# A change to a kernel

A Trainium2 kernel in raw Bass. Each change is traced through the code before it is run; then its result is given, and at the end why.

## The inputs

The reference program's inputs, by name, type and shape:

~~~text
L0_attn_x: float32 [8, 256, 128]
L0_attn_Wq: float32 [8, 128, 128]
L0_attn_bq: float32 [8, 128]
L0_attn_Wk: float32 [8, 128, 128]
L0_attn_bk: float32 [8, 128]
L0_attn_Wv: float32 [8, 128, 128]
L0_attn_bv: float32 [8, 128]
L0_attn_Wo: float32 [8, 128, 128]
L0_attn_bo: float32 [8, 128]
L0_attn_ln1_s: float32 [8, 128]
L0_attn_ln1_b: float32 [8, 128]
L0_attn_Wf1: float32 [8, 128, 512]
L0_attn_bf1: float32 [8, 512]
L0_attn_Wf2: float32 [8, 512, 128]
L0_attn_bf2: float32 [8, 128]
L0_attn_ln2_s: float32 [8, 128]
L0_attn_ln2_b: float32 [8, 128]
L0_ffn_router_w: float32 [128, 8]
L0_ffn_gate_w: float32 [8, 128, 128]
L0_ffn_up_w: float32 [8, 128, 128]
L0_ffn_down_w: float32 [8, 128, 128]
L0_ffn_shared_gate_w: float32 [128, 256]
L0_ffn_shared_up_w: float32 [128, 256]
L0_ffn_shared_down_w: float32 [256, 128]
L0_c: float32 [8, 128]
L0_wmod: float32 [128, 768]
~~~

## The kernel

This version passes the check below. Parts that the changes do not touch are left out, as marked.

~~~python
import math
from contextlib import ExitStack
import concourse.bass as bass
from concourse import mybir
ALU = mybir.AluOpType
ACT = mybir.ActivationFunctionType
F32 = mybir.dt.float32
BF16 = mybir.dt.bfloat16
AX_X = mybir.AxisListType.X
P = 128
NB, L, D = 8, 256, 128
LAYERS, F = 8, 512
E = 8
G = 512
CH = NB * L // G
HB = G // L
# ... lines 17 to 23 stand in the diff
                w_router, w_unit, ident_in, select_in, lower_in, out):
    with ExitStack() as ctx:
        def sb(name, shape, dt=F32):
            return ctx.enter_context(nc.sbuf_tensor(name, shape, dt))
        def sem(name):
            return ctx.enter_context(nc.semaphore(name))
        ident = sb("ident", [P, P])
        wqkv = sb("wqkv", [P, 3 * P])
        wo = sb("wo", [P, P])
        wf1 = sb("wf1", [P, F])
# ... lines 34 to 38 left out
        vbf2 = sb("vbf2", [P, 1])
        vln2 = sb("vln2", [P, 2])
        x0 = sb("x0", [P, CH, T, D])
        xs = [sb(f"xs{c}", [P, G]) for c in range(CH)]
        x2 = [sb(f"x2_{c}", [P, G]) for c in range(CH)]
        vt = [sb(f"vt{c}", [P, G]) for c in range(CH)]
        ek, eq = sb("ek", [P, G]), sb("eq", [P, G])
        mk, mq = sb("mk", [P, G]), sb("mq", [P, G])
        kk, qq, kv_full = sb("kk", [P, G]), sb("qq", [P, G]), sb("kv_full", [P, G])
        lden, dd = sb("lden", [P, G]), sb("dd", [P, G])
        rk_elu, rq_elu, kpos = sb("elu_k_fm", [P, G]), sb("elu_q_fm", [P, G]), sb("kpos", [P, HB])
        ksum, kvsum, rk = sb("ksum", [P, HB]), sb("kvsum", [P, HB]), sb("rk", [P, HB])
        ck, nck = sb("ck", [P, HB]), sb("nck", [P, HB])
        g1, y1, g2, y2 = sb("g1", [P, G]), sb("y1", [P, G]), sb("g2", [P, G]), sb("y2", [P, G])
        hid = sb("hid", [P, FJ, G])
        xh = {k: sb(f"xh{k}", [P, T, D]) for k in "IBDF"}
        st = {k: sb(f"st{k}", [P, T, 6]) for k in "IBDF"}
        dif, mn, sq, dif2, mean = ({k: sb(f"{name}{k}", [P, T]) for k in "IBDF"}
                                   for name in ("dif", "mn", "sq", "dif2", "mean"))
        ve = {k: sb(f"ve{k}", [P, T]) for k in "IBDF"}
        rs = {k: sb(f"rs{k}", [P, T]) for k in "IBDF"}
        ones = sb("ones", [P, G])
        c_eps, c_lneps, c_half = sb("c_eps", [P, 1]), sb("c_lneps", [P, 1]), sb("c_half", [P, T])
        ct, sct = sb("ct", [P, NB]), sb("sct", [P, NB])
        wmod = sb("wmod", [P, 6 * D])
        mod = sb("mod", [P, 6, NB])
        m1 = sb("m1", [P, 2, NB])
        gt = sb("gt", [P, 2, NB])
        gsg, gab = sb("gsg", [P, 2, NB]), sb("gab", [P, 2, NB])
        wr = sb("wr", [P, E])
        wu = sb("wu", [P, U, 3, P])
        sel32, sel = sb("sel32", [3 * E, E * P]), sb("sel", [3 * E, E * P], BF16)
        lower = sb("lower", [P, E * E])
        zf = sb("zf", [P, G])
        hf = [sb(f"hf{c}", [P, G]) for c in range(CH)]
        mx, lg, ex = sb("mx", [P, T]), sb("lg", [P, T, E]), sb("ex", [P, T, E])
        sm, rsm = sb("sm", [P, T]), sb("rsm", [P, T])
        cmp_gt, cmp_eq = sb("cmp_gt", [P, T, E * E]), sb("cmp_eq", [P, T, E * E])
        cmp_lo, cmp_all = sb("cmp_lo", [P, T, E * E]), sb("cmp_all", [P, T, E * E])
        rank, comb, comb2 = sb("rank", [P, T, E]), sb("comb", [P, T, E]), sb("comb2", [P, T, E])
        res1, res2 = sb("res1", [P, T, E]), sb("res2", [P, T, E])
        cs = sb("cs", [P, T, 3, E], BF16)
        identb = sb("identb", [P, P], BF16)
        cst = [sb(f"cst{c}", [3 * E, G], BF16) for c in range(CH)]
        sg = [sb(f"sg{i}", [P, G]) for i in range(2)]
        su = [sb(f"su{i}", [P, G]) for i in range(2)]
        sc = [sb(f"sc{i}", [P, G]) for i in range(2)]
        yf = sb("yf", [P, G])
        ot = [sb(f"ot{i}", [P, T, D]) for i in range(2)]
# ... lines 88 to 93 stand in the diff
        consts_set = sem("consts_set")
        silu_c, mod_mm, mod_copied, mod_done = sem("silu_c"), sem("mod_mm"), sem("mod_copied"), sem("mod_done")
        ga_parts = sem("ga_parts")
        k_mm, q_mm, v_mm = sem("k_mm"), sem("q_mm"), sem("v_mm")
        ek_ready, eq_ready = sem("ek_ready"), sem("eq_ready")
        elu_k, elu_q, kpos_ready = sem("elu_k"), sem("elu_q"), sem("kpos_ready")
        mk_ready, k_ready, mq_ready, q_ready = sem("mk_ready"), sem("k_ready"), sem("mq_ready"), sem("q_ready")
        rk_ready, kv_ready, ck_ready, nck_ready = sem("rk_ready"), sem("kv_ready"), sem("ck_ready"), sem("nck_ready")
        lden_ready, dd_ready, v_ready = sem("lden_ready"), sem("dd_ready"), sem("v_ready")
        wo_mm, g1_ready, y1_ready = sem("wo_mm"), sem("g1_ready"), sem("y1_ready")
        ff1_mm, h_ready, ff2_mm, g2_ready, y2_ready = (sem("ff1_mm"), sem("h_ready"), sem("ff2_mm"),
                                                       sem("g2_ready"), sem("y2_ready"))
        x2_ready, x_ready = sem("x2_ready"), sem("x_ready")
        to_tm = {k: sem(f"to_tm{k}") for k in "BDF"}
        bn_done = {k: sem(f"bn_done{k}") for k in "IBDF"}
        agg_done = {k: sem(f"agg_done{k}") for k in "IBDF"}
        var_ready = {k: sem(f"var_ready{k}") for k in "IBDF"}
        rstd_ready = {k: sem(f"rstd_ready{k}") for k in "IBDF"}
        normed = {k: sem(f"normed{k}") for k in "IBDF"}
        to_fm = {k: sem(f"to_fm{k}") for k in "IBDF"}
        zf_ready, x_new, hf_ready = sem("zf_ready"), sem("x_new"), sem("hf_ready")
        moe_consts, score_mm, mx_ready, lg_ready, ex_ready = (sem("moe_consts"), sem("score_mm"), sem("mx_ready"),
                                                              sem("lg_ready"), sem("ex_ready"))
        rt = sem("rt")
        cs_ready, cst_mm, cst_ready = sem("cs_ready"), sem("cst_mm"), sem("cst_ready")
        gate_mm, up_mm, bc_mm, down_mm = sem("gate_mm"), sem("up_mm"), sem("bc_mm"), sem("down_mm")
        sg_ready, su_ready, sc_ready = sem("sg_ready"), sem("su_ready"), sem("sc_ready")
        yf_ready, out_tm, ot_ready, stored = sem("yf_ready"), sem("out_tm"), sem("ot_ready"), [sem(f"stored{i}") for i in range(2)]
        x_rows = x.rearrange("(c h p j) d -> p c h j d", c=CH, h=HB, p=P)
        out_rows = out.rearrange("(c h p j) d -> p c h j d", c=CH, h=HB, p=P)
        def half(ap, h):
            return ap[:, h * L:(h + 1) * L]
        def has(n):
            return not isinstance(n, int) or 0 <= n < NI
        def wait(eng, s, value):
# ... lines 129 to 135 stand in the diff
            with eng.Fori(0, LAYERS - 1) as i:
# ... lines 137 to 144 stand in the diff
            sp.dma_start(ident[:], ident_in).then_inc(ld["const"], 16)
            for c in range(CH):
                sp.dma_start(x0[:, c, :, :].rearrange("p (h j) d -> p h j d", h=HB), x_rows[:, c]).then_inc(ld["x0"][c], 16)
            sp.dma_start(ct[:], c_t).then_inc(ld["mod"], 16)
            sp.dma_start(wmod[:], w_mod).then_inc(ld["mod"], 16)
            def layer_loads(l, first):
                if not first:
                    sp.wait_ge(v_mm, CH * l)
                sp.dma_start(wqkv[:], w_qkv[l]).then_inc(ld["wqkv"], 16)
# ... lines 154 to 194 left out
        MOE_LOADS = 16 * (3 + U)
        @block.tensor
        def _(pe):
            def transposes(out_bank, src, done):
                for j in range(T):
                    t = src[:, j, :] if len(src.shape) == 3 else src[:, j * P:(j + 1) * P]
                    mm = nc.tensor.transpose(out_bank[:, j * P:(j + 1) * P], t, ident[:])
                mm.then_inc(done, 1)
            pe.wait_ge(ld["const"], 16)
            pe.wait_ge(ld["mod"], 32)
            pe.wait_ge(silu_c, 1)
            for m in range(6):
                mm = nc.tensor.matmul(ps_y[:, m * NB:(m + 1) * NB], wmod[:, m * D:(m + 1) * D], sct[:],
                                      start=True, stop=True)
            mm.then_inc(mod_mm, 1)
# ... lines 210 to 216 stand in the diff
                    if c == 0:
                        pe.wait_ge(ld["wqkv"], 4 * a + 16)
                    if has(a - 3):
                        pe.wait_ge(h_ready, 4 * (a - 3) + 4)
                    elif has(a - 1):
                        pe.wait_ge(elu_k, a)
                    nc.tensor.matmul(ps_k[:], wqkv[:, 0:P], xs[c][:], start=True, stop=True).then_inc(k_mm, 1)
                    if has(a - 1):
                        pe.wait_ge(elu_q, a)
# ... lines 226 to 251 left out
                def ff2(j):
# ... lines 253 to 255 left out
                    mm = nc.tensor.matmul(ps_f0[:], wf2[:, j, :], hid[:, j, :], start=(j == 0), stop=(j == FJ - 1))
# ... lines 257 to 262 left out
                if has(b):
                    pe.wait_ge(v_ready, b + 1)
                    if (c - 1) % CH == 0:
                        pe.wait_ge(ld["wo"], 4 * b + 16)
                    wait(pe, x2_ready, b)
                    if isinstance(b, int) and b == 0:
                        pe.wait_ge(x_ready, CH)
                    nc.tensor.matmul(ps_b[:], wo[:], vt[(c - 1) % CH][:], start=True, stop=True).then_inc(wo_mm, 1)
# ... lines 271 to 276 stand in the diff
                    pe.wait_ge(y1_ready, b + 1)
                    transposes(ps_b, y1, to_tm["B"])
                if has(d):
                    pe.wait_ge(normed["D"], d + 1)
                    transposes(ps_d, xh["D"], to_fm["D"])
                if has(f):
# ... lines 283 to 315 stand in the diff
                if u == 0 and c:
# ... lines 317 to 351 stand in the diff
            nc.scalar.activation(sct[:], ct[:], ACT.Silu).then_inc(silu_c, 1)
            act.wait_ge(mod_done, 1)
            for c in range(CH):
                act.wait_ge(to_fm["I"], c + 1)
                for h in range(HB):
                    b = c * HB + h
                    ev = nc.scalar.activation(half(xs[c], h), half([ps_f0, ps_f1, ps_b, ps_d][c], h), ACT.Identity,
# ... lines 359 to 365 stand in the diff
                    if (c - 3) % CH == 0:
                        act.wait_ge(ld["vbf2"], 4 * d + 16)
                    nc.scalar.activation(g2[:], ps_f0[:], ACT.Gelu_apprx_tanh, bias=vbf2[:, 0:1]).then_inc(g2_ready, 1)
                if has(a) or has(b):
                    nc.scalar.preload_act_table_set(LN_SET)
                if has(b):
                    act.wait_ge(q_ready, b + 1)
                    act.wait_ge(k_ready, b + 1)
                    for h in range(HB):
                        ln = nc.scalar.activation(half(lden, h), half(qq, h), ACT.Ln,
                                                  bias=c_eps[:, 0:1], scale=ksum[:, h:h + 1])
                    ln.then_inc(lden_ready, 1)
                    act.wait_ge(lden_ready, b + 1)
                    nc.scalar.activation(dd[:], lden[:], ACT.Exp, bias=c_lneps[:, 0:1], scale=-1.0).then_inc(dd_ready, 1)
                if has(a):
                    act.wait_ge(k_mm, a + 1)
                    if c == 0:
                        act.wait_ge(ld["va"], 4 * a + 16)
                    nc.scalar.activation(ek[:], ps_k[:], ACT.Exp, bias=va[:, 0:1]).then_inc(ek_ready, 1)
                    act.wait_ge(q_mm, a + 1)
                    nc.scalar.activation(eq[:], ps_q[:], ACT.Exp, bias=va[:, 1:2]).then_inc(eq_ready, 1)
                for j in range(FJ):
                    if has(f):
                        act.wait_ge(ff1_mm, 4 * f + j + 1)
                        if j == 0 and (c - 2) % CH == 0:
                            act.wait_ge(ld["vbf1"], 4 * f + 16)
                        nc.scalar.activation(hid[:, j, :], ps_ff[j][:], ACT.Gelu_apprx_tanh,
                                             bias=vbf1[:, j:j + 1]).then_inc(h_ready, 1)
                    if j == 0 and has(b):
                        act.wait_ge(wo_mm, b + 1)
# ... lines 396 to 401 stand in the diff
                            act.wait_ge(ld["vln2"], 4 * d + 16)
# ... lines 403 to 425 stand in the diff
            nc.gpsimd.memset(c_half[:], -0.5).then_inc(consts_set, 1)
            nc.gpsimd.memset(c_eps[:], EPS_Z).then_inc(consts_set, 1)
            nc.gpsimd.memset(c_lneps[:], math.log(EPS_Z)).then_inc(consts_set, 1)
            pool.wait_ge(consts_set, 4)
            def rstd(k, n):
                pool.wait_ge(var_ready[k], n + 1)
                nc.gpsimd.tensor_tensor(rs[k][:], ve[k][:], c_half[:], ALU.pow).then_inc(rstd_ready[k], 1)
            for c in range(CH):
                rstd("I", c)
            def slot(s, c, l):
                a, b, d = s, s - 1, s - 3
                if has(d):
                    pool.wait_ge(g2_ready, d + 1)
                    nc.gpsimd.tensor_tensor(y2[:], g2[:], x2[(c - 3) % CH][:], ALU.add).then_inc(y2_ready, 1)
                    rstd("D", d)
                if has(b):
                    pool.wait_ge(g1_ready, b + 1)
                    nc.gpsimd.tensor_tensor(y1[:], g1[:], xs[(c - 1) % CH][:], ALU.add).then_inc(y1_ready, 1)
                if has(a):
                    pool.wait_ge(elu_q, a + 1)
                    nc.gpsimd.tensor_tensor(qq[:], rq_elu[:], ones[:], ALU.add).then_inc(q_ready, 1)
# ... lines 447 to 454 stand in the diff
                for j in range(T):
                    bn = nc.vector.bn_stats(st[k][:, j, :], src[:, j, :])
                bn.then_inc(bn_done[k], 1)
                dve.wait_ge(bn_done[k], n + 1)
                s_even, s_odd = st[k][:, :, 1:3], st[k][:, :, 4:6]
                nc.vector.tensor_tensor(dif[k][:], s_even[:, :, 0], s_odd[:, :, 0], ALU.subtract)
                nc.vector.tensor_tensor(mn[k][:], s_even[:, :, 0], s_odd[:, :, 0], ALU.add)
                nc.vector.scalar_tensor_tensor(out=sq[k][:], in0=s_even[:, :, 1], scalar=D * eps, in1=s_odd[:, :, 1],
                                               op0=ALU.add, op1=ALU.add).then_inc(agg_done[k], 1)
                dve.wait_ge(agg_done[k], 2 * n + 1)
                nc.vector.scalar_tensor_tensor(out=dif2[k][:], in0=dif[k][:], scalar=0.25, in1=dif[k][:],
                                               op0=ALU.mult, op1=ALU.mult)
                nc.vector.tensor_scalar(mean[k][:], mn[k][:], 0.5, None, ALU.mult).then_inc(agg_done[k], 1)
                dve.wait_ge(agg_done[k], 2 * n + 2)
                nc.vector.scalar_tensor_tensor(out=ve[k][:], in0=sq[k][:], scalar=1.0 / D, in1=dif2[k][:],
                                               op0=ALU.mult, op1=ALU.add).then_inc(var_ready[k], 1)
            def normalize(k, n, src):
                dve.wait_ge(rstd_ready[k], n + 1)
                for j in range(T):
                    ap = nc.vector.tensor_scalar(xh[k][:, j, :], src[:, j, :], mean[k][:, j:j + 1], rs[k][:, j:j + 1],
                                                 ALU.subtract, ALU.mult)
                ap.then_inc(normed[k], 1)
            def tiles(ps):
                return ps[:].rearrange("p (t d) -> p t d", t=T)
            dve.wait_ge(mod_mm, 1)
            nc.vector.tensor_copy(mod[:].rearrange("p m b -> p (m b)"), ps_y[:, 0:6 * NB]).then_inc(mod_copied, 1)
            dve.wait_ge(mod_copied, 1)
            for i, (cc, gg) in enumerate(((1, 2), (4, 5))):
                nc.vector.tensor_scalar(m1[:, i, :], mod[:, cc, :], 1.0, None, ALU.add).then_inc(ga_parts, 1)
                nc.vector.tensor_scalar(gsg[:, i, :], mod[:, gg, :], 0.0, 2.0, ALU.is_ge, ALU.mult).then_inc(ga_parts, 1)
                nc.vector.scalar_tensor_tensor(out=gab[:, i, :], in0=mod[:, gg, :], scalar=-1.0, in1=mod[:, gg, :],
                                               op0=ALU.mult, op1=ALU.max).then_inc(ga_parts, 1)
# ... lines 487 to 489 left out
            nc.vector.scalar_tensor_tensor(out=gt[:], in0=gsg[:], scalar=-1.0, in1=gab[:],
                                           op0=ALU.add, op1=ALU.mult).then_inc(mod_done, 1)
            for c in range(CH):
                dve.wait_ge(ld["x0"][c], 16)
                stats("I", c, x0[:, c], EPS_MOD)
# ... lines 495 to 501 stand in the diff
                    if (c - 2) % CH == 0:
                        dve.wait_ge(ld["vln1"], 4 * f + 16)
                    nc.vector.tensor_scalar(x2[(c - 2) % CH][:], ps_b[:], vln1[:, 0:1], vln1[:, 1:2],
                                            ALU.mult, ALU.add).then_inc(x2_ready, 1)
# ... lines 506 to 511 stand in the diff
                    for h in range(HB):
                        vv = nc.vector.tensor_scalar(half(vt[(c - 1) % CH], h), half(dd, h), nck[:, h:h + 1],
                                                     ck[:, h:h + 1], ALU.mult, ALU.add)
                    vv.then_inc(v_ready, 1)
                if has(a):
                    if c == 0:
                        dve.wait_ge(ld["va"], 16 * l + 16)
                    dve.wait_ge(ek_ready, a + 1)
                    nc.vector.tensor_scalar(mk[:], ek[:], 1.0, -1.0, ALU.min, ALU.add).then_inc(mk_ready, 1)
# ... lines 521 to 524 left out
                    normalize("D", d, tiles(ps_d))
# ... lines 526 to 540 left out
                    stats("B", b, tiles(ps_b), EPS_LN)
                if has(a):
# ... lines 543 to 547 left out
                    kv.then_inc(kv_ready, 1)
                    dve.wait_ge(kpos_ready, a + 1)
                    nc.vector.reciprocal(rk[:], kpos[:]).then_inc(rk_ready, 1)
                if has(b):
                    normalize("B", b, tiles(ps_b))
                if has(a):
                    dve.wait_ge(kv_ready, a + 1)
                    dve.wait_ge(rk_ready, a + 1)
                    nc.vector.tensor_tensor(ck[:], kvsum[:], rk[:], ALU.mult).then_inc(ck_ready, 1)
# ... lines 557 to 640 stand in the diff
    from concourse.bass_utils import run_bass_kernel_spmd
    def w(name):
        return np.asarray(inputs[name])
    def stack(*names):
        return np.ascontiguousarray(np.stack([w(n) for n in names], axis=-1))
    select = np.zeros((3, E, E, P), np.float32)
# ... lines 647 to 658 stand in the diff
        "w_o": w("L0_attn_Wo"),
        "w_f1": w("L0_attn_Wf1"),
        "w_f2": w("L0_attn_Wf2").reshape(LAYERS, FJ, P, D).transpose(0, 2, 1, 3),
        "v_a": stack("L0_attn_bk", "L0_attn_bq", "L0_attn_bv"),
        "v_bo": stack("L0_attn_bo"),
        "v_ln1": stack("L0_attn_ln1_s", "L0_attn_ln1_b"),
        "v_bf1": w("L0_attn_bf1").reshape(LAYERS, FJ, P).transpose(0, 2, 1),
# ... lines 666 to 678 left out
    result = nc.dram_tensor("out_0", (NB * L, D), F32, kind="ExternalOutput").ap()
# ... lines 680 to 682 left out
~~~

## The check

Each version is built for the chip and then run in the instruction-level simulator with its race detector on. The run must end, and the outputs must be finite and agree with the reference within bounds. A version can fail by a data race, a semaphore race, a deadlock, NaN or inf, wrong values, a read of memory that it has not written, or a refusal by the build. The simulator fills memory that was never written with NaN and refuses most reads of bytes that still belong to an earlier tile.

## Change 1, to the kernel above

~~~diff
--- before.py
+++ after.py
@@ -17,7 +17,8 @@
 T = G // P
 FJ = F // P
 NI = LAYERS * CH
-U = E + 2
+SHARED = 2
+U = SHARED + E
 EPS_LN, EPS_Z, EPS_MOD = 1e-6, 1e-6, 1e-5
 LN_SET = "natural_log_exp_and_others"
 def adaln_block(nc, x, w_qkv, w_o, w_f1, w_f2, v_a, v_bo, v_ln1, v_bf1, v_bf2, v_ln2, c_t, w_mod,
@@ -88,6 +89,7 @@
         bank = [ctx.enter_context(nc.psum_tensor(f"bank{i}", [P, G], F32)) for i in range(8)]
         ps_k, ps_q, ps_v, ps_f0, ps_f1, ps_b, ps_d, ps_y = bank
         ps_ff = [ps_f0, ps_f1, ps_y, ps_k]
+        gate_bank, up_bank = [ps_k, ps_f1], [ps_b, ps_f0]
         ld = {k: sem(f"ld_{k}") for k in ("const", "mod", "moe", "wqkv", "va", "wo", "vbo", "vln1",
                                           "wf1", "vbf1", "wf2", "vbf2", "vln2")}
         ld["x0"] = [sem(f"ld_x0_{c}") for c in range(CH)]
@@ -129,7 +131,7 @@
             if not isinstance(value, int) or value > 0:
                 eng.wait_ge(s, value)
         def routed(i):
-            return i // U * E + min(i % U, E)
+            return i // U * E + max(i % U - SHARED, 0)
         def slots(eng, one_slot):
             for s in range(CH - 1):
                 one_slot(s, s % CH, s // CH)
@@ -137,8 +139,7 @@
                 for j in range(CH):
                     s = CH - 1 + j
                     one_slot(i * CH + s, s % CH, i + s // CH)
-            for s in range(NI - 1, NI + CH - 1):
-                one_slot(s, s % CH, s // CH)
+            one_slot(NI - 1, CH - 1, LAYERS - 1)
         block = ctx.enter_context(nc.Block())
         @block.sync
         def _(sp):
@@ -210,7 +211,7 @@
             for c in range(CH):
                 pe.wait_ge(normed["I"], c + 1)
                 transposes([ps_f0, ps_f1, ps_b, ps_d][c], xh["I"], to_fm["I"])
-            def slot(s, c, l):
+            def slot(s, c, l, between=None):
                 a, b, f, d = s, s - 1, s - 2, s - 3
                 if has(a):
                     pe.wait_ge(x_ready, a + 1)
@@ -271,6 +272,8 @@
                 if has(f):
                     ff2(0)
                     ff1(3)
+                if between:
+                    between()
                 if has(f):
                     ff2(1)
                 if has(b):
@@ -283,33 +286,46 @@
                     ff2(2)
                     ff2(3)
             slots(pe, slot)
-            def prep(c):
+            last = NI - 1
+            def zf_to_tm(c):
                 pe.wait_ge(zf_ready, c + 1)
+                if c == 0:
+                    pe.wait_ge(elu_q, NI)
+                if c:
+                    pe.wait_ge(x_new, c)
+                if c >= 2:
+                    pe.wait_ge(lg_ready, c - 1)
+                transposes(ps_q, zf, to_tm["F"])
+            def norm_to_fm(c):
+                pe.wait_ge(normed["F"], c + 1)
+                pe.wait_ge(kv_ready, NI)
                 if c:
                     pe.wait_ge(hf_ready, c)
-                transposes(ps_b, zf, to_tm["F"])
-                pe.wait_ge(normed["F"], c + 1)
-                transposes(ps_b, xh["F"], to_fm["F"])
+                if c >= 2:
+                    pe.wait_ge(cst_ready, c - 1)
+                transposes(ps_v, xh["F"], to_fm["F"])
+            def scores(c):
                 pe.wait_ge(hf_ready, c + 1)
+                pe.wait_ge(x_new, min(c + 2, CH))
+                if c:
+                    pe.wait_ge(lg_ready, c)
+                for j in range(T):
+                    mm = nc.tensor.matmul(ps_q[:, j * E:(j + 1) * E], hf[c][:, j * P:(j + 1) * P], wr[:],
+                                          start=True, stop=True)
+                mm.then_inc(score_mm, 1)
+            def weights_to_fm(c):
+                pe.wait_ge(cs_ready, c + 1)
+                pe.wait_ge(hf_ready, min(c + 2, CH))
                 if c:
                     pe.wait_ge(cst_ready, c)
-                for j in range(T):
-                    mm = nc.tensor.matmul(ps_d[:, j * E:(j + 1) * E], hf[c][:, j * P:(j + 1) * P], wr[:],
-                                          start=True, stop=True)
-                mm.then_inc(score_mm, 1)
-                pe.wait_ge(cs_ready, c + 1)
-                psb = ps_d[:].bitcast(BF16)
+                psb = ps_v[:].bitcast(BF16)
                 for j in range(T):
                     mm = nc.tensor.transpose(psb[0:3 * E, j * P:(j + 1) * P],
                                              cs[:, j, :, :].rearrange("p a e -> p (a e)"), identb[:])
                 mm.then_inc(cst_mm, 1)
-            pe.wait_ge(ld["moe"], MOE_LOADS)
-            pe.wait_ge(moe_consts, 2)
-            for c in range(CH):
-                prep(c)
             def down(i):
                 c, u = divmod(i, U)
-                if u < E:
+                if u >= SHARED:
                     pe.wait_ge(sc_ready, routed(i) + 1)
                 else:
                     pe.wait_ge(su_ready, i + 1)
@@ -317,35 +333,77 @@
                     pe.wait_ge(yf_ready, HB * c)
                 mm = nc.tensor.matmul(ps_y[:], wu[:, u, 2, :], sc[i % 2][:], start=(u == 0), stop=(u == U - 1))
                 mm.then_inc(down_mm, 1)
-            def finish(c):
+            def result_to_tm(c):
                 pe.wait_ge(yf_ready, HB * (c + 1))
+                pe.wait_ge(lg_ready, CH)
                 if c:
                     pe.wait_ge(ot_ready, c)
-                transposes(ps_b, yf, out_tm)
-            gb = [ps_k, ps_q]
-            ub = [ps_v, ps_f0]
+                transposes(ps_q, yf, out_tm)
+            zf_to_tm(0)
+            slot(NI, 0, LAYERS)
+            zf_to_tm(1)
+            slot(NI + 1, 1, LAYERS, lambda: norm_to_fm(0))
+            pe.wait_ge(ld["moe"], MOE_LOADS)
+            scores(0)
+            pe.wait_ge(h_ready, FJ * NI)
+            pe.wait_ge(x2_ready, NI)
             for i in range(CH * U):
                 c, u = divmod(i, U)
+                if i == 0:
+                    zf_to_tm(2)
+                if i == 1:
+                    pe.wait_ge(y2_ready, NI)
+                    pe.wait_ge(x_ready, last + CH)
+                    transposes(ps_d, y2, to_tm["D"])
+                    norm_to_fm(1)
+                if i == 2:
+                    pe.wait_ge(moe_consts, 2)
+                    weights_to_fm(0)
+                if i == 3:
+                    scores(1)
+                if i == 4:
+                    norm_to_fm(2)
+                if i == 6:
+                    zf_to_tm(3)
+                if i == 7:
+                    weights_to_fm(1)
+                if i == 8:
+                    scores(2)
+                if i == 9:
+                    norm_to_fm(3)
+                if i == 10:
+                    scores(3)
+                if i == 12:
+                    weights_to_fm(2)
+                if i == 15:
+                    weights_to_fm(3)
                 if u == 0:
                     pe.wait_ge(hf_ready, c + 1)
+                if i == 1:
+                    pe.wait_ge(g2_ready, NI)
                 if i >= 2:
                     pe.wait_ge(sg_ready, i - 1)
-                nc.tensor.matmul(gb[i % 2][:], wu[:, u, 0, :], hf[c][:], start=True, stop=True).then_inc(gate_mm, 1)
+                nc.tensor.matmul(gate_bank[i % 2][:], wu[:, u, 0, :], hf[c][:], start=True, stop=True).then_inc(gate_mm, 1)
                 if i >= 2:
                     pe.wait_ge(su_ready, i - 1)
-                nc.tensor.matmul(ub[i % 2][:], wu[:, u, 1, :], hf[c][:], start=True, stop=True).then_inc(up_mm, 1)
-                if u < E:
-                    if u == 0:
-                        pe.wait_ge(cst_ready, c + 1)
-                    if i:
-                        pe.wait_ge(sc_ready, routed(i))
-                    nc.tensor.matmul(ps_f1[:], sel[:, u * P:(u + 1) * P], cst[c][:], start=True, stop=True).then_inc(bc_mm, 1)
+                nc.tensor.matmul(up_bank[i % 2][:], wu[:, u, 1, :], hf[c][:], start=True, stop=True).then_inc(up_mm, 1)
                 if i:
                     down(i - 1)
-                if u == 1 and c:
-                    finish(c - 1)
+                if i == 2:
+                    pe.wait_ge(normed["D"], NI)
+                    transposes(ps_d, xh["D"], to_fm["D"])
+                    pe.wait_ge(x_ready, NI + CH)
+                if u >= SHARED:
+                    if u == SHARED:
+                        pe.wait_ge(cst_ready, c + 1)
+                    if routed(i):
+                        pe.wait_ge(sc_ready, routed(i))
+                    e = u - SHARED
+                    nc.tensor.matmul(ps_d[:], sel[:, e * P:(e + 1) * P], cst[c][:], start=True, stop=True).then_inc(bc_mm, 1)
+                if u == 3 and c:
+                    result_to_tm(c - 1)
             down(CH * U - 1)
-            finish(CH - 1)
+            result_to_tm(CH - 1)
         @block.scalar
         def _(act):
             act.wait_ge(ld["mod"], 32)
@@ -359,7 +417,7 @@
                                               bias=mod[:, 0, b:b + 1], scale=m1[:, 0, b:b + 1])
                 ev.then_inc(x_ready, 1)
             act.wait_ge(consts_set, 4)
-            def slot(s, c, l):
+            def slot(s, c, l, between=None):
                 a, b, f, d = s, s - 1, s - 2, s - 3
                 if has(d):
                     act.wait_ge(ff2_mm, d + 1)
@@ -396,6 +454,8 @@
                         if (c - 1) % CH == 0:
                             act.wait_ge(ld["vbo"], 4 * b + 16)
                         nc.scalar.activation(g1[:], ps_b[:], ACT.Gelu_apprx_tanh, bias=vbo[:, 0:1]).then_inc(g1_ready, 1)
+                    if j == 1 and between:
+                        between()
                     if j == 3 and has(d):
                         act.wait_ge(to_fm["D"], d + 1)
                         if (c - 3) % CH == 0:
@@ -403,23 +463,50 @@
                         nc.scalar.activation(xs[(c - 3) % CH][:], ps_d[:], ACT.Identity,
                                              bias=vln2[:, 1:2], scale=vln2[:, 0:1]).then_inc(x_ready, 1)
             slots(act, slot)
-            for c in range(CH):
+            def second_norm(c):
                 act.wait_ge(to_fm["F"], c + 1)
                 for h in range(HB):
                     b = c * HB + h
-                    ev = nc.scalar.activation(half(hf[c], h), half(ps_b, h), ACT.Identity,
+                    ev = nc.scalar.activation(half(hf[c], h), half(ps_v, h), ACT.Identity,
                                               bias=mod[:, 3, b:b + 1], scale=m1[:, 1, b:b + 1])
                 ev.then_inc(hf_ready, 1)
+            def exponentials(c):
                 act.wait_ge(lg_ready, c + 1)
                 nc.scalar.activation(ex[:], lg[:], ACT.Exp).then_inc(ex_ready, 1)
+            def weights(c):
                 act.wait_ge(cst_mm, c + 1)
-                nc.scalar.activation(cst[c][:], ps_d[:].bitcast(BF16)[0:3 * E, 0:G], ACT.Copy).then_inc(cst_ready, 1)
-            gb = [ps_k, ps_q]
+                nc.scalar.activation(cst[c][:], ps_v[:].bitcast(BF16)[0:3 * E, 0:G], ACT.Copy).then_inc(cst_ready, 1)
+            slot(NI, 0, LAYERS)
+            slot(NI + 1, 1, LAYERS, lambda: second_norm(0))
+            act.wait_ge(ff2_mm, NI)
+            nc.scalar.activation(g2[:], ps_f0[:], ACT.Gelu_apprx_tanh, bias=vbf2[:, 0:1]).then_inc(g2_ready, 1)
+            exponentials(0)
             for i in range(CH * U):
+                if i == 1:
+                    second_norm(1)
+                if i == 2:
+                    weights(0)
+                if i == 3:
+                    act.wait_ge(to_fm["D"], NI)
+                    nc.scalar.activation(xs[CH - 1][:], ps_d[:], ACT.Identity,
+                                         bias=vln2[:, 1:2], scale=vln2[:, 0:1]).then_inc(x_ready, 1)
+                if i == 4:
+                    exponentials(1)
+                    second_norm(2)
+                if i == 7:
+                    weights(1)
+                if i == 9:
+                    exponentials(2)
+                    second_norm(3)
+                if i == 12:
+                    exponentials(3)
+                    weights(2)
+                if i == 15:
+                    weights(3)
                 act.wait_ge(gate_mm, i + 1)
                 if i >= 2:
                     act.wait_ge(su_ready, i - 1)
-                nc.scalar.activation(sg[i % 2][:], gb[i % 2][:], ACT.Silu).then_inc(sg_ready, 1)
+                nc.scalar.activation(sg[i % 2][:], gate_bank[i % 2][:], ACT.Silu).then_inc(sg_ready, 1)
         @block.gpsimd
         def _(pool):
             nc.gpsimd.memset(ones[:], 1.0).then_inc(consts_set, 1)
@@ -447,8 +534,13 @@
                 if has(b):
                     rstd("B", b)
             slots(pool, slot)
-            for c in range(CH):
-                rstd("F", c)
+            slot(NI, 0, LAYERS)
+            rstd("F", 0)
+            slot(NI + 1, 1, LAYERS)
+            rstd("F", 1)
+            slot(NI + 2, 2, LAYERS)
+            rstd("F", 2)
+            rstd("F", 3)
         @block.vector
         def _(dve):
             def stats(k, n, src, eps):
@@ -495,7 +587,7 @@
                 if c:
                     dve.wait_ge(to_fm["I"], c)
                 normalize("I", c, x0[:, c])
-            def slot(s, c, l):
+            def slot(s, c, l, between=None):
                 a, b, f, d = s, s - 1, s - 2, s - 3
                 if has(f):
                     dve.wait_ge(to_fm["B"], f + 1)
@@ -506,6 +598,8 @@
                 if has(d):
                     dve.wait_ge(to_tm["D"], d + 1)
                     stats("D", d, tiles(ps_d), EPS_LN)
+                if between:
+                    between()
                 if has(b):
                     dve.wait_ge(nck_ready, b + 1)
                     dve.wait_ge(dd_ready, b + 1)
@@ -557,84 +651,135 @@
                     dve.wait_ge(ck_ready, a + 1)
                     nc.vector.tensor_scalar(nck[:], ck[:], -1.0, None, ALU.mult).then_inc(nck_ready, 1)
             slots(dve, slot)
+            STEPS = 12
             def step(n, op):
                 op.then_inc(rt, 1)
                 dve.wait_ge(rt, n)
-            dve.wait_ge(ld["moe"], MOE_LOADS)
-            nc.vector.tensor_copy(sel[:], sel32[:]).then_inc(moe_consts, 1)
-            nc.vector.tensor_copy(identb[:], ident[:]).then_inc(moe_consts, 1)
-            STEPS = 13
-            for c in range(CH):
+            def scaled(c):
                 dve.wait_ge(x_ready, NI + c + 1)
                 for h in range(HB):
                     b = c * HB + h
                     z = nc.vector.tensor_scalar(half(zf, h), half(xs[c], h), gt[:, 0, b:b + 1], None, ALU.mult)
                 z.then_inc(zf_ready, 1)
+            def residual(c):
                 dve.wait_ge(to_tm["F"], c + 1)
-                nc.vector.tensor_tensor(x0[:, c], tiles(ps_b), x0[:, c], ALU.add).then_inc(x_new, 1)
+                nc.vector.tensor_tensor(x0[:, c], tiles(ps_q), x0[:, c], ALU.add).then_inc(x_new, 1)
                 dve.wait_ge(x_new, c + 1)
                 stats("F", c, x0[:, c], EPS_MOD)
+            def second_norm(c):
+                if c:
+                    dve.wait_ge(to_fm["F"], c)
                 normalize("F", c, x0[:, c])
+            own = lg[:].unsqueeze(3).to_broadcast([P, T, E, E])
+            other = lg[:].unsqueeze(2).to_broadcast([P, T, E, E])
+            low = lower[:].rearrange("p (a b) -> p a b", a=E).unsqueeze(1).to_broadcast([P, T, E, E])
+            def v4(t):
+                return t[:].rearrange("p t (a b) -> p t a b", a=E)
+            def route_scores(c):
+                n = STEPS * c
                 dve.wait_ge(score_mm, c + 1)
-                n = STEPS * c
-                sc3 = ps_d[:, 0:T * E].rearrange("p (t e) -> p t e", t=T)
-                nc.vector.tensor_reduce(mx[:], sc3, AX_X, ALU.max).then_inc(mx_ready, 1)
-                dve.wait_ge(mx_ready, c + 1)
-                nc.vector.tensor_tensor(lg[:], sc3, mx[:].unsqueeze(2).to_broadcast([P, T, E]),
+                score = ps_q[:, 0:T * E].rearrange("p (t e) -> p t e", t=T)
+                step(n + 1, nc.vector.tensor_reduce(mx[:], score, AX_X, ALU.max))
+                nc.vector.tensor_tensor(lg[:], score, mx[:].unsqueeze(2).to_broadcast([P, T, E]),
                                         ALU.subtract).then_inc(lg_ready, 1)
                 dve.wait_ge(lg_ready, c + 1)
-                own = lg[:].unsqueeze(3).to_broadcast([P, T, E, E])
-                other = lg[:].unsqueeze(2).to_broadcast([P, T, E, E])
-                low = lower[:].rearrange("p (a b) -> p a b", a=E).unsqueeze(1).to_broadcast([P, T, E, E])
-                def v4(t):
-                    return t[:].rearrange("p t (a b) -> p t a b", a=E)
-                step(n + 1, nc.vector.tensor_tensor(v4(cmp_gt), other, own, ALU.is_gt))
+                nc.vector.tensor_tensor(v4(cmp_gt), other, own, ALU.is_gt)
                 step(n + 2, nc.vector.tensor_tensor(v4(cmp_eq), other, own, ALU.is_equal))
+            def route_ranks(c):
+                n = STEPS * c
                 step(n + 3, nc.vector.tensor_tensor(v4(cmp_lo), v4(cmp_eq), low, ALU.mult))
                 step(n + 4, nc.vector.tensor_tensor(cmp_all[:], cmp_gt[:], cmp_lo[:], ALU.add))
                 step(n + 5, nc.vector.tensor_reduce(rank[:], v4(cmp_all), AX_X, ALU.add))
                 dve.wait_ge(ex_ready, c + 1)
                 step(n + 6, nc.vector.tensor_reduce(sm[:], ex[:], AX_X, ALU.add))
-                step(n + 7, nc.vector.reciprocal(rsm[:], sm[:]))
-                step(n + 8, nc.vector.scalar_tensor_tensor(out=comb[:], in0=rank[:], scalar=1.5, in1=ex[:],
+                nc.vector.reciprocal(rsm[:], sm[:])
+                step(n + 7, nc.vector.scalar_tensor_tensor(out=comb[:], in0=rank[:], scalar=1.5, in1=ex[:],
                                                            op0=ALU.is_lt, op1=ALU.mult))
-                step(n + 9, nc.vector.tensor_tensor(comb2[:], comb[:], rsm[:].unsqueeze(2).to_broadcast([P, T, E]),
+            def route_weights(c):
+                n = STEPS * c
+                step(n + 8, nc.vector.tensor_tensor(comb2[:], comb[:], rsm[:].unsqueeze(2).to_broadcast([P, T, E]),
                                                     ALU.mult))
                 if c:
                     dve.wait_ge(cst_mm, c)
-                step(n + 10, nc.vector.tensor_copy(cs[:, :, 0, :], comb2[:]))
-                step(n + 11, nc.vector.tensor_tensor(res1[:], comb2[:], cs[:, :, 0, :], ALU.subtract))
-                step(n + 12, nc.vector.tensor_copy(cs[:, :, 1, :], res1[:]))
-                step(n + 13, nc.vector.tensor_tensor(res2[:], res1[:], cs[:, :, 1, :], ALU.subtract))
+                step(n + 9, nc.vector.tensor_copy(cs[:, :, 0, :], comb2[:]))
+                step(n + 10, nc.vector.tensor_tensor(res1[:], comb2[:], cs[:, :, 0, :], ALU.subtract))
+                step(n + 11, nc.vector.tensor_copy(cs[:, :, 1, :], res1[:]))
+                step(n + 12, nc.vector.tensor_tensor(res2[:], res1[:], cs[:, :, 1, :], ALU.subtract))
                 nc.vector.tensor_copy(cs[:, :, 2, :], res2[:]).then_inc(cs_ready, 1)
-            def finish(c):
+            def result(c):
                 dve.wait_ge(out_tm, c + 1)
                 if c >= 2:
                     dve.wait_ge(stored[c % 2], 16 * (c // 2))
-                nc.vector.tensor_tensor(ot[c % 2][:], tiles(ps_b), x0[:, c], ALU.add).then_inc(ot_ready, 1)
-            ub = [ps_v, ps_f0]
+                nc.vector.tensor_tensor(ot[c % 2][:], tiles(ps_q), x0[:, c], ALU.add).then_inc(ot_ready, 1)
+            scaled(0)
+            slot(NI, 0, LAYERS)
+            residual(0)
+            scaled(1)
+            def between():
+                residual(1)
+                second_norm(0)
+            slot(NI + 1, 1, LAYERS, between)
+            dve.wait_ge(ld["moe"], MOE_LOADS)
+            nc.vector.tensor_copy(sel[:], sel32[:]).then_inc(moe_consts, 1)
+            nc.vector.tensor_copy(identb[:], ident[:]).then_inc(moe_consts, 1)
+            route_scores(0)
+            scaled(2)
+            second_norm(1)
+            route_ranks(0)
+            route_weights(0)
             for i in range(CH * U):
                 c, u = divmod(i, U)
+                if i == 0:
+                    residual(2)
+                if i == 1:
+                    dve.wait_ge(to_tm["D"], NI)
+                    stats("D", NI - 1, tiles(ps_d), EPS_LN)
+                if i == 2:
+                    normalize("D", NI - 1, tiles(ps_d))
+                    second_norm(2)
+                if i == 3:
+                    route_scores(1)
+                if i == 4:
+                    route_ranks(1)
+                    scaled(3)
+                if i == 5:
+                    route_weights(1)
+                if i == 6:
+                    residual(3)
+                if i == 7:
+                    second_norm(3)
+                if i == 8:
+                    route_scores(2)
+                if i == 9:
+                    route_ranks(2)
+                if i == 10:
+                    route_weights(2)
+                if i == 11:
+                    route_scores(3)
+                if i == 12:
+                    route_ranks(3)
+                if i == 13:
+                    route_weights(3)
                 dve.wait_ge(sg_ready, i + 1)
                 dve.wait_ge(up_mm, i + 1)
                 if i >= 2:
                     dve.wait_ge(down_mm, i - 1)
-                if u < E:
-                    nc.vector.tensor_tensor(su[i % 2][:], ub[i % 2][:], sg[i % 2][:], ALU.mult).then_inc(su_ready, 1)
+                if u >= SHARED:
+                    nc.vector.tensor_tensor(su[i % 2][:], up_bank[i % 2][:], sg[i % 2][:], ALU.mult).then_inc(su_ready, 1)
                     dve.wait_ge(su_ready, i + 1)
                     dve.wait_ge(bc_mm, routed(i) + 1)
-                    nc.vector.tensor_tensor(sc[i % 2][:], ps_f1[:], su[i % 2][:], ALU.mult).then_inc(sc_ready, 1)
+                    nc.vector.tensor_tensor(sc[i % 2][:], ps_d[:], su[i % 2][:], ALU.mult).then_inc(sc_ready, 1)
                 else:
-                    nc.vector.tensor_tensor(sc[i % 2][:], ub[i % 2][:], sg[i % 2][:], ALU.mult).then_inc(su_ready, 1)
-                if u == 2 and c:
-                    finish(c - 1)
+                    nc.vector.tensor_tensor(sc[i % 2][:], up_bank[i % 2][:], sg[i % 2][:], ALU.mult).then_inc(su_ready, 1)
+                if u == 4 and c:
+                    result(c - 1)
                 if u == U - 1:
                     dve.wait_ge(down_mm, i + 1)
                     for h in range(HB):
                         b = c * HB + h
                         nc.vector.tensor_scalar(half(yf, h), half(ps_y, h), gt[:, 1, b:b + 1], None,
                                                 ALU.mult).then_inc(yf_ready, 1)
-            finish(CH - 1)
+            result(CH - 1)
 def kernel(**inputs):
     import numpy as np
     import concourse.bacc as bacc
@@ -647,12 +792,12 @@
     for e in range(E):
         select[:, e, e, :] = 1.0
     lower = np.broadcast_to(np.tril(np.ones((E, E), np.float32), -1).reshape(1, E * E), (P, E * E))
-    sg = w("L0_ffn_shared_gate_w").reshape(D, 2, P).transpose(0, 1, 2)
+    sg = w("L0_ffn_shared_gate_w").reshape(D, 2, P)
     su = w("L0_ffn_shared_up_w").reshape(D, 2, P)
     sd = w("L0_ffn_shared_down_w").reshape(2, P, D).transpose(1, 0, 2)
-    gates = np.concatenate([w("L0_ffn_gate_w").transpose(1, 0, 2), sg], axis=1)
-    ups = np.concatenate([w("L0_ffn_up_w").transpose(1, 0, 2), su], axis=1)
-    downs = np.concatenate([w("L0_ffn_down_w").transpose(1, 0, 2), sd], axis=1)
+    gates = np.concatenate([sg, w("L0_ffn_gate_w").transpose(1, 0, 2)], axis=1)
+    ups = np.concatenate([su, w("L0_ffn_up_w").transpose(1, 0, 2)], axis=1)
+    downs = np.concatenate([sd, w("L0_ffn_down_w").transpose(1, 0, 2)], axis=1)
     arrays = {
         "x": w("L0_attn_x").reshape(NB * L, D),
         "w_qkv": np.concatenate([w("L0_attn_Wk"), w("L0_attn_Wq"), w("L0_attn_Wv")], axis=2),
~~~

### Trace

1. Hunks in order.
 - Constants: `SHARED = 2`, `U = SHARED + E` = 10, so U keeps its value.
 - `gate_bank` is [ps_k, ps_f1] and `up_bank` is [ps_b, ps_f0].
 - `routed` now counts units with u >= 2. `slots` stops at slot NI-1 = 31.
 - PE: `slot` takes `between`. New parts are `zf_to_tm` (ps_q), `norm_to_fm` (ps_v), `scores` (ps_q), `weights_to_fm` (ps_v) and `result_to_tm` (ps_q). The drain of slots 32 and 33 is explicit and slot 34 is folded into the unit loop. The broadcast moves to ps_d.
 - ACT: the same drain, with `second_norm`, `exponentials` and `weights` placed by unit number.
 - Pool: `slot(NI..NI+2)` alternate with `rstd("F", 0..3)`.
 - DVE: `scaled`, `residual`, `second_norm` and the `route_*` parts, STEPS 12, all interleaved with the drain.
 - Host: shared units come first in gates, ups and downs. The no-op transpose is dropped.

2. Is `routed` right? i=0,1 give 0; i=2 gives 0; i=3 gives 1; i=9 gives 7; i=10 gives 8; i=12 gives 8. The broadcast at i=2 makes bc_mm 1 and DVE waits `routed(i) + 1` = 1. Before it, PE waits sc_ready only if routed(i) is nonzero, and the count matches the units already multiplied. `e = u - SHARED` selects the expert, and the host arrays have the same order. This is consistent.

3. x_ready: CH = 4 at the start, then CH + d + 1 after item d. `scaled(0)` waits for 33, so d = 28, written in slot 31. `scaled(1)` waits for 34, d = 29, slot 32. `scaled(2)` waits for 35, d = 30, slot 33. `scaled(3)` waits for 36, d = 31, which ACT writes at i=3; DVE asks at i=4. Each value can be reached.

4. Could the first drain slots deadlock? PE `zf_to_tm(0)` needs zf_ready 1 from `scaled(0)`, which stands before DVE `slot(NI)`. `residual(0)` needs to_tm F 1, issued before PE slot 32. PE `zf_to_tm(1)` needs zf_ready 2 and x_new 1, both issued by DVE after its slot 32, which needs only PE's slot 32. In slot 33 DVE's `between` needs to_tm F 2 (issued by PE before slot 33) and rstd_ready F 1 (Pool, after slot 32). PE asks for normed F 1 in its own `between`, after its slot-33 transposes of D. Those need the DVE normalize D, which follows DVE's `between`, and that `between` needs nothing from PE's later part. No cycle shows.

5. zf has one buffer. `scaled(1)` rewrites it after `residual(0)` waited `to_tm["F"], 1`, so the transpose had read it. `scaled(2)` follows `residual(1)` likewise, and `scaled(3)` at i=4 follows `residual(2)` at i=0. zf is safe.

6. The F statistics are also single buffers: `mean["F"]`, `ve["F"]`, `rs["F"]` are each [P, T], with no index by chunk. Formerly stats F c was followed at once by normalize F c. Now the DVE order is:
 - `residual(0)` = stats F 0, writing mean and ve; var_ready F = 1.
 - `scaled(1)`, then slot 33 up to `between`.
 - `residual(1)` = stats F 1, with `nc.vector.tensor_scalar(mean[k][:], mn[k][:], 0.5, ...)` and the write of ve; var_ready F = 2.
 - `second_norm(0)` = `normalize("F", 0, x0[:, 0])`, which waits only `rstd_ready["F"], 1` and reads `mean["F"]` and `rs["F"]`.
 Does mean still hold chunk 0? It does not: stats F 1 has replaced it, and no line rewrites it in between. The first chunk would be centred on the means of chunk 1.

7. What of ve? Pool's `rstd("F", 0)` reads it; DVE's stats F 1 overwrites it without waiting rstd_ready F. In slot 33, d = 30, DVE first waits `to_tm["D"], d + 1` = 31, which follows PE's wait on y2_ready 31. Pool issued that y2 add after rstd F 0. Through that chain, and the strict FIFO of the Pool queue, ve is likely ordered. The Trainium skill warns that the Q7 cores run past one another between instructions, yet the semaphore comes only when all eight have finished the later one, and each core takes its share in order. This suspicion closes.

8. What of rs? Pool runs `slot(NI + 1)`: y2 and rstd D for d = 30, where var_ready D 31 comes from stats D, before DVE's `between`. Next is `rstd("F", 1)`: it waits `var_ready["F"], 2` and writes `rs["F"]`. DVE's last instruction in `residual(1)` raises var_ready F to 2, and its next instructions are the four `tensor_scalar` of normalize F 0, which read `rs["F"]`. Their wait, rstd_ready F >= 1, was met by rstd F 0. Pool waits for no normed F, and DVE does not wait for rstd_ready F 2. So Pool's write of 4 columns and DVE's four reads both follow the same increment, with nothing between them. The engines synchronize only by semaphores, so this is an unordered write against reads of the same SBUF bytes on every schedule.

9. The other chunks: `second_norm(1)` follows `scaled(2)` and precedes `residual(2)` at i=0; its rs is from rstd F 1, awaited as rstd_ready 2. `second_norm(2)` at i=2 follows `residual(2)` and precedes `residual(3)` at i=6; `second_norm(3)` is at i=7. Only the pair inside `between` is in the wrong order.

10. Banks, briefly. ps_d: PE at i=1 waits x_ready 35 before transposing y2; at i=2 it waits normed D 32 before rewriting, and x_ready 36 before the broadcast. ps_v: `weights_to_fm(0)` at i=2 waits hf_ready 2 after `norm_to_fm(1)` at i=1. `norm_to_fm(2)` at i=4 waits cst_ready 1. ps_q: `scores(0)` waits x_new 2, and `zf_to_tm(2)` waits lg_ready 1. `scores(1)` waits x_new 3. ps_f1 is first a gate bank at i=1, after h_ready FJ*NI; ps_f0 at i=1 is guarded by g2_ready NI. These hold.

11. `nc.vector.reciprocal(rsm[:], sm[:])` has no increment, but the next `step(n + 7)` waits for a later DVE instruction, and rsm is read only in step n + 8. cmp_gt is covered by step n + 2 in the same way.

12. Weighing: the rs["F"] conflict between Pool's rstd F 1 and DVE's normalize F 0 is certain in the dependency structure and is met in slot 33, before any output exists. The stale mean of step 6 would give wrong finite values for chunk 0, seen only when outputs are compared. With the race detector on, the forecast is a data race on `rs["F"]` first.

Verdict before the run: it fails with a data race (chance of passing: 3 in 100).

### Result

The version failed with a data race.

~~~text
RaceCondition: Single-core race (core 0)
WRITE(rsF) without proper synchronization with prior op READ(rsF) which is DVE instruction #1450, but this WRITE is only synchronized with DVE instructions through #1449.
Prior Instruction I-2369 : DVE TensorScalarPtr wait:S[rstd_readyF]>=1 out=[dt.float32@xhF_set:[[512, 128], [1, 128]]] in=[dt.float32@x0_set:[[2048, 128], [1, 128]], dt.float32@meanF_set:[[4, 128], [1, 1]], dt.float32@rsF_set:[[4, 128], [1, 1]]] op0=AluOpType.subtract reverse0=False op1=AluOpType.mult reverse1=False apply_transpose=False is_tensor_scalar_addr=False is_scalar_tensor_tensor=False is_tensor_tensor_scan=False negate_second_output=False 
Current Instruction I-1642 :  PL TensorTensor wait:S[var_readyF]>=2 out=[dt.float32@rsF_set:[[4, 128], [1, 4]]] in=[dt.float32@veF_set:[[4, 128], [1, 4]], dt.float32@c_half_set:[[4, 128], [1, 4]]] op=AluOpType.pow  update:S[rstd_readyF]++1
~~~

## Trying a fix

Steps 6 and 8 found it. DVE #1450, I-2369, is a normalize F 0 read of rsF; Pool's I-1642 is rstd F 1, released at var_readyF 2 and covering DVE only through #1449. The change's `between` runs `residual(1)` before `second_norm(0)`; that order must be reversed.

~~~diff
--- before.py
+++ after.py
@@ -717,6 +717,6 @@
             scaled(1)
             def between():
+                second_norm(0)
                 residual(1)
-                second_norm(0)
             slot(NI + 1, 1, LAYERS, between)
             dve.wait_ge(ld["moe"], MOE_LOADS)
~~~

The increment of var_ready F to 2 now follows the reads of mean and rs for chunk 0, which orders both overwrites. The normalize waits only for rstd F 1, which Pool issues after slot 32, so no cycle appears. PE meets x_new 2 and normed F 1 as before. Counts and space stay the same. A hidden fault in the unit loop or in left-out lines remains the main risk. Chance of passing: 88 in 100.

The patched version passed the check.

The pass confirms that swapping the two calls cures the fault, on rs and on the stale mean alike; it was not run on a chip. Every part of the change stays. The forecast's "which orders both overwrites" holds for `rs["F"]` only: DVE itself overwrites `mean["F"]`, before that increment, and it is DVE's waits on its own later increments (`x_new`, `bn_done["F"]`, `agg_done["F"]`), which now stand between the two, that order this overwrite after chunk 0's reads. The forecast's "waits only for rstd F 1" should read `rstd_ready["F"]` at 1, raised by `rstd("F", 0)`; `rstd("F", 1)` stands after Pool's slot 33. Step 9's other chunks need no mending.

## Why change 1 failed

The deciding rule, that only semaphores order engines, is stated by the Trainium skill ("Trainium Architecture — The Big Picture"). The wait of `normalize("F", 0, ...)` for `rstd_ready["F"]` at 1 is met by `rstd("F", 0)` and does not hold back `rstd("F", 1)`.

In the passing kernel `stats` and `normalize` of one chunk stood together, so `var_ready` c+2 was raised only after `normalize` c.

A chip would be harmed too (not run): the write can replace rs under the reads, and `mean["F"]` already holds chunk 1's values whatever the timing.

The trace in hindsight. The forecast was right, by the true cause: step 8 decided it, after step 6 found the order inside `between`. The failing run stopped before any output could be compared, so it does not show the stale mean of step 6, but that follows from the printed order.

Step 4 is false in two places, though its conclusion is untouched. "after its slot-33 transposes of D. Those need the DVE normalize D": PE's `between()` stands before `ff2(1)` and before `transposes(ps_d, xh["D"], to_fm["D"])`, the transposes that wait for `normed["D"]`. "which needs only PE's slot 32": DVE's slot 32 also waits for ACT through `dd_ready` 32 (b = 31) and for Pool through `rstd_ready["D"]` (d = 29).

Steps 4, 7 and 10 lean partly on left-out lines of PE's slot. The failing run left the bank orders of step 10 open; the patched version passed with those lines untouched, so the check found no fault in them.

To carry over. When a change moves the statistics of the next chunk ahead of the normalization of the previous one, check every single-buffered tile between them, and whether the semaphore that lets another engine overwrite it is raised after the old chunk's last read.
